# A change to a kernel

A Trainium2 kernel in Tile for eight cores. Each change is traced through the code before it is run; then its result is given, and at the end why.

## The reference

~~~python
import numpy as np
import jax
import jax.numpy as jnp
def _softmax(x, axis=-1):
    return jax.nn.softmax(x, axis=axis)
def _gelu(x):
    return jax.nn.gelu(x, approximate=True)
def _silu(x):
    return jax.nn.silu(x)
def _sigmoid(x):
    return jax.nn.sigmoid(x)
def _layernorm(x, axis=-1, eps=1e-05):
    m = jnp.mean(x, axis=axis, keepdims=True)
    v = jnp.var(x, axis=axis, keepdims=True)
    return (x - m) / jnp.sqrt(v + eps)
def _scatter_add(tgt, idx, src, axis=0):
    return tgt.at[idx].add(src)
def _segment_sum(src, seg, n):
    return jax.ops.segment_sum(src, seg, n)
kernel_name = 'mk_seq_preln_d1_jaxref_r8_322291'
def setup_float32(seed: int=0):
    np.random.seed(seed)
    _w = jnp.asarray
    def _L0_attn_setup():
        import jax, jax.numpy as jnp
        import numpy as np
        D_MODEL = 128
        NUM_HEADS = 16
        D_K = D_MODEL // NUM_HEADS
        MAX_LEN = 128
        BATCH = 8
        SEQ = 128
        key = jax.random.key(0)
        ks = jax.random.split(key, 12)
        s = 0.02
        inp = {'x': jax.random.normal(ks[0], (BATCH, SEQ, D_MODEL), dtype=jnp.float32), 'Wq': jax.random.normal(ks[1], (D_MODEL, D_MODEL), dtype=jnp.float32) * s, 'bq': jnp.zeros((D_MODEL,), dtype=jnp.float32), 'Wk': jax.random.normal(ks[2], (D_MODEL, D_MODEL), dtype=jnp.float32) * s, 'bk': jnp.zeros((D_MODEL,), dtype=jnp.float32), 'Wv': jax.random.normal(ks[3], (D_MODEL, D_MODEL), dtype=jnp.float32) * s, 'bv': jnp.zeros((D_MODEL,), dtype=jnp.float32), 'Wo': jax.random.normal(ks[4], (D_MODEL, D_MODEL), dtype=jnp.float32) * s, 'bo': jnp.zeros((D_MODEL,), dtype=jnp.float32), 'relative_k': jax.random.normal(ks[5], (2 * MAX_LEN - 1, D_K), dtype=jnp.float32), 'relative_v': jax.random.normal(ks[6], (2 * MAX_LEN - 1, D_K), dtype=jnp.float32)}
        return inp
    _L0_attn_in = _L0_attn_setup()
    def _L0_ffn_setup():
        import jax, jax.numpy as jnp
        import numpy as np
        TOP_K = 2
        def gelu(x):
            return jax.nn.gelu(x, approximate=False)
        key = jax.random.key(0)
        ks = jax.random.split(key, 6)
        B, L, D, H, E, S = (4, 256, 128, 256, 8, 2)
        sd = 0.02
        return {'x': jax.random.normal(ks[0], (B, L, D), dtype=jnp.float32), 'router_w': jax.random.normal(ks[1], (D, E), dtype=jnp.float32) * sd, 'router_b': jnp.zeros((E,), dtype=jnp.float32), 'w1': jax.random.normal(ks[2], (E, D, H), dtype=jnp.float32) * sd, 'b1': jnp.zeros((E, H), dtype=jnp.float32), 'w2': jax.random.normal(ks[3], (E, H, D), dtype=jnp.float32) * sd, 'b2': jnp.zeros((E, D), dtype=jnp.float32), 'sw1': jax.random.normal(ks[4], (S, D, H), dtype=jnp.float32) * sd, 'sb1': jnp.zeros((S, H), dtype=jnp.float32), 'sw2': jax.random.normal(ks[5], (S, H, D), dtype=jnp.float32) * sd, 'sb2': jnp.zeros((S, D), dtype=jnp.float32)}
    _L0_ffn_in = _L0_ffn_setup()
    _d = {'L0_attn_x': _L0_attn_in['x'], 'L0_attn_Wq': _L0_attn_in['Wq'], 'L0_attn_bq': _L0_attn_in['bq'], 'L0_attn_Wk': _L0_attn_in['Wk'], 'L0_attn_bk': _L0_attn_in['bk'], 'L0_attn_Wv': _L0_attn_in['Wv'], 'L0_attn_bv': _L0_attn_in['bv'], 'L0_attn_Wo': _L0_attn_in['Wo'], 'L0_attn_bo': _L0_attn_in['bo'], 'L0_attn_relative_k': _L0_attn_in['relative_k'], 'L0_attn_relative_v': _L0_attn_in['relative_v'], 'L0_ffn_router_w': _L0_ffn_in['router_w'], 'L0_ffn_router_b': _L0_ffn_in['router_b'], 'L0_ffn_w1': _L0_ffn_in['w1'], 'L0_ffn_b1': _L0_ffn_in['b1'], 'L0_ffn_w2': _L0_ffn_in['w2'], 'L0_ffn_b2': _L0_ffn_in['b2'], 'L0_ffn_sw1': _L0_ffn_in['sw1'], 'L0_ffn_sb1': _L0_ffn_in['sb1'], 'L0_ffn_sw2': _L0_ffn_in['sw2'], 'L0_ffn_sb2': _L0_ffn_in['sb2']}
    _x0 = _d['L0_attn_x']
    _d['L0_attn_x'] = jax.random.normal(jax.random.fold_in(jax.random.key(0), 1), (16, 512, 128), dtype=_x0.dtype)
    del _x0
    return _d
def reference_float32(L0_attn_x, L0_attn_Wq, L0_attn_bq, L0_attn_Wk, L0_attn_bk, L0_attn_Wv, L0_attn_bv, L0_attn_Wo, L0_attn_bo, L0_attn_relative_k, L0_attn_relative_v, L0_ffn_router_w, L0_ffn_router_b, L0_ffn_w1, L0_ffn_b1, L0_ffn_w2, L0_ffn_b2, L0_ffn_sw1, L0_ffn_sb1, L0_ffn_sw2, L0_ffn_sb2):
    def _L0_attn_ref(x, Wq, bq, Wk, bk, Wv, bv, Wo, bo, relative_k, relative_v):
        import jax, jax.numpy as jnp
        import numpy as np
        D_MODEL = 128
        NUM_HEADS = 16
        D_K = D_MODEL // NUM_HEADS
        MAX_LEN = 128
        BATCH = 8
        SEQ = 128
        B, L, D = x.shape
        H, dk = (NUM_HEADS, D_K)
        Q = (x @ Wq.T + bq).reshape(B, L, H, dk).transpose(0, 2, 1, 3)
        K = (x @ Wk.T + bk).reshape(B, L, H, dk).transpose(0, 2, 1, 3)
        V = (x @ Wv.T + bv).reshape(B, L, H, dk).transpose(0, 2, 1, 3)
        rel_pos = jnp.arange(L)[None, :] - jnp.arange(L)[:, None] + (MAX_LEN - 1)
        rel_k = relative_k[rel_pos]
        rel_v = relative_v[rel_pos]
        scale = 1.0 / np.sqrt(dk).astype(np.float32)
        scores = jnp.einsum('bhld,bhrd->bhlr', Q, K) * scale
        scores = scores + jnp.einsum('bhld,lrd->bhlr', Q, rel_k)
        attn = jax.nn.softmax(scores, axis=-1)
        out = jnp.einsum('bhlr,bhrd->bhld', attn, V)
        out = out + jnp.einsum('bhlr,lrd->bhld', attn, rel_v)
        out = out.transpose(0, 2, 1, 3).reshape(B, L, D)
        return out @ Wo.T + bo
    def _L0_ffn_ref(x, router_w, router_b, w1, b1, w2, b2, sw1, sb1, sw2, sb2):
        import jax, jax.numpy as jnp
        import numpy as np
        TOP_K = 2
        def gelu(x):
            return jax.nn.gelu(x, approximate=False)
        B, L, D = x.shape
        E = router_b.shape[0]
        S = sw1.shape[0]
        xf = x.reshape(-1, D)
        sh = gelu(jnp.einsum('nd,sdh->snh', xf, sw1) + sb1[:, None, :])
        shared_out = (jnp.einsum('snh,shd->nd', sh, sw2) + sb2.sum(0)) / S
        gates = xf @ router_w + router_b
        topv, topi = jax.lax.top_k(gates, TOP_K)
        probs = jax.nn.softmax(topv, axis=-1)
        comb = jnp.einsum('nke,nk->ne', jax.nn.one_hot(topi, E, dtype=xf.dtype), probs)
        h = gelu(jnp.einsum('nd,edh->enh', xf, w1) + b1[:, None, :])
        y = jnp.einsum('enh,ehd->end', h, w2) + b2[:, None, :]
        moe_out = jnp.einsum('ne,end->nd', comb, y)
        return (shared_out + moe_out).reshape(B, L, D)
    x = L0_attn_x
    x = x + _L0_attn_ref(_layernorm(x, axis=-1), L0_attn_Wq, L0_attn_bq, L0_attn_Wk, L0_attn_bk, L0_attn_Wv, L0_attn_bv, L0_attn_Wo, L0_attn_bo, L0_attn_relative_k, L0_attn_relative_v)
    x = x + _L0_ffn_ref(_layernorm(x, axis=-1), L0_ffn_router_w, L0_ffn_router_b, L0_ffn_w1, L0_ffn_b1, L0_ffn_w2, L0_ffn_b2, L0_ffn_sw1, L0_ffn_sb1, L0_ffn_sw2, L0_ffn_sb2)
    return x
_drawn_inputs = setup_float32
def setup_float32(seed=0):
    import zlib
    import numpy as np
    out = dict(_drawn_inputs(seed))
    spreads = {'L0_attn_bq': (0.0, 0.703),
     'L0_attn_bk': (0.0, 0.8),
     'L0_attn_bv': (0.0, 0.358),
     'L0_attn_bo': (0.0, 0.1),
     'L0_ffn_router_b': (0.0, 0.1),
     'L0_ffn_b1': (0.0, 0.688),
     'L0_ffn_b2': (0.0, 0.1),
     'L0_ffn_sb1': (0.0, 0.689),
     'L0_ffn_sb2': (0.0, 0.1)}
    factors = {'L0_attn_Wk': 8.0, 'L0_attn_Wv': 8.0}
    for name, (base, spread) in spreads.items():
        noise = np.random.default_rng([zlib.crc32(name.encode()), seed]).standard_normal(out[name].shape)
        drawn = base * np.exp(spread * noise) if base else spread * noise
        out[name] = jnp.asarray(drawn.astype(out[name].dtype))
    for name, factor in factors.items():
        out[name] = (out[name] * factor).astype(out[name].dtype)
    return out
def setup_inputs():
    return {k: jnp.asarray(v).astype(jnp.bfloat16) for k, v in setup_float32(0).items()}
def reference(**inputs):
    out = reference_float32(**{k: v.astype(jnp.float32) for k, v in inputs.items()})
    return jax.tree.map(lambda v: v.astype(jnp.bfloat16), out)
~~~

## The kernel

This version passes the check below. Parts that the changes do not touch are left out, as marked.

~~~python
import math
import concourse.bass as bass
from concourse import mybir
from concourse.masks import make_identity
BF = mybir.dt.bfloat16
F32 = mybir.dt.float32
ACT = mybir.ActivationFunctionType
ALU = mybir.AluOpType
AX = mybir.AxisListType
ENG = mybir.EngineType
OFF = 505
UW = 1024
# ... lines 13 to 18 left out
def kernel(tc, ins, outs):
    nc = tc.nc
    PE, DVE, SC, PL, SP = nc.tensor, nc.vector, nc.scalar, nc.gpsimd, nc.sync
    out = outs[0]
    x = ins["L0_attn_x"]
# ... lines 24 to 26 left out
    es = ExitStack()
    with es:
        cst = es.enter_context(tc.sbuf_pool(name="cst", bufs=1))
        dram = es.enter_context(tc.tile_pool(name="dram", bufs=1, space=bass.MemoryType.DRAM))
        apool = es.enter_context(tc.sbuf_pool(name="apool", bufs=8))
        fes = ExitStack()
        fr = fes.enter_context(tc.sbuf_pool(name="fr", bufs=1))
        es.enter_context(tc.manual_schedule(engines={ENG.PE, ENG.Activation, ENG.DVE, ENG.Pool}))
        def mm(o, l, r, start, stop=True):
            return PE.matmul(o, l, r, start=start, stop=stop, skip_group_check=True)
        rk, rv = ins["L0_attn_relative_k"], ins["L0_attn_relative_v"]
# ... lines 38 to 44 stand in the diff
        for hf in range(2):
# ... lines 46 to 57 stand in the diff
        DVE.memset(ones[:], 1.0)
        warm = cst.tile([128, 8], F32, name="warm")
        SC.activation(warm[:], ones[:], ACT.Exp)
        neghalf = cst.tile([128, 8], F32, name="neghalf")
        DVE.memset(neghalf[:], -0.5)
        euler = cst.tile([128, 8], F32, name="euler")
        DVE.memset(euler[:], math.e)
        ident = cst.tile([128, 128], BF, name="ident")
        make_identity(nc, ident[:])
        for c in range(2):
            DVE.memset(QL[:, c].rearrange("p l k b i -> p (l k b i)"), 0.0)
        wbase = 6 - 2 * q
        early = cst.tile([128, 4], BF, name="early")
        ql0 = QL[:, 0].rearrange("p l k b i -> p (l k b i)")
        DVE.tensor_copy(early[:, 0:1], ql0[:, bass.ds(wbase, 1)])
        DVE.tensor_copy(early[:, 1:2], ql0[:, bass.ds(q, 1)])
        extv = dram.tile([1024, 9], BF, name="extv")
        PL.dma_start(out=extv[0:129, 0:8], in_=rv[0:1, :].broadcast_to([129, 8]))
        PL.dma_start(out=extv[129:384, 0:8], in_=rv[:, :])
        PL.dma_start(out=extv[384:639, 0:8], in_=rv[:, :])
        PL.dma_start(out=extv[639:1024, 0:8], in_=rv[254:255, :].broadcast_to([385, 8]))
        PL.dma_start(out=extv[:, 8:9].rearrange("(p s) o -> p s o", p=128), in_=ones[:].unsqueeze(2))
        wbase = 6 - 2 * q
        maskh = cst.tile([128, 8], F32, name="maskh")
        DVE.tensor_reduce(maskh[:], ident[:].rearrange("p (f k d) -> p k f d", f=2, k=8), AX.XY, ALU.add)
        maskg = cst.tile([128, 4], F32, name="maskg")
        DVE.tensor_reduce(maskg[:], ident[:].rearrange("p (j g d) -> p g j d", j=4, g=4), AX.XY, ALU.add)
        selb = cst.tile([128, 8, 128], BF, name="selb")
        def build_selb():
            idv = ident[:].rearrange("p (f b k) -> p b f k", f=2, b=8)
            for b in range(8):
                PL.tensor_copy(selb[:, b, :].rearrange("p (m d) -> p m d", d=8).rearrange("p (f k) d -> p f k d", f=2),
                               idv[:, b].unsqueeze(3).broadcast_to([128, 2, 8, 8]))
        psS = es.enter_context(tc.psum_pool(name="psS", bufs=3))
        psA = es.enter_context(tc.psum_pool(name="psA", bufs=1))
        def ps2(dt=F32, n=1024):
            return psS.tile([128, n], dt, name="S")
        flip = [0]
        def ps1(dt=F32):
            flip[0] ^= 1
            return psA.tile([128, 512 if dt is F32 else 1024], dt, name="av" if flip[0] else "ar")
        wT = cst.tile([128, 4, 128], BF, name="wT")
        wc = fr.tile([128, 3, 128], BF, name="wc")
# ... lines 101 to 106 stand in the diff
        KT2 = cst.tile([128, 2, 8, 128], BF, name="KT2")
        V = cst.tile([128, 4, 8, 128], BF, name="V")
        xnTo = fr.tile([128, 4, 8, 16, 2], BF, name="xnTo")
        Qall = fr.tile([128, 4, 8, 32], BF, name="Qall")
        Qli = fr.tile([128, 3, 8, 8, 4], BF, name="Qli")
        Qd = dram.tile([3, 128, 256], BF, name="Qd")
        Qx = cst.tile([128, 8, 8, 128], BF, name="Qx")
# ... lines 114 to 116 left out
        def center(i):
            SC.activation(wj[:], wnat[:, i, :], ACT.Copy, scale=-1.0 / 128, accum_out=wnm[:, i:i + 1])
            SC.activation(wc[:, i, :], wnat[:, i, :], ACT.Identity, bias=wnm[:, i:i + 1])
        def bn(c, lo, hi):
            for i in range(lo, hi):
                DVE.bn_stats(stt[:, c, i, :], xt[:, c, i, :])
        def variance(pool, st, v, n, shape):
# ... lines 124 to 127 left out
            DVE.scalar_tensor_tensor(sv[:], st[(*at, 2)], 128e-5, st[(*at, 5)], ALU.add, ALU.add)
            DVE.scalar_tensor_tensor(d[:], d[:], 0.25, d[:], ALU.mult, ALU.mult)
            DVE.scalar_tensor_tensor(v, sv[:], 1.0 / 128, d[:], ALU.mult, ALU.add)
        def chunk_var(c, lo=0, hi=8):
            variance(fr, stt[:, c, lo:hi], var1[:, c, lo:hi], f"a{c}{lo}", [hi - lo])
            PL.tensor_tensor(rstd1[:, c, lo:hi], var1[:, c, lo:hi], neghalf[:, lo:hi], ALU.pow)
# ... lines 134 to 144 left out
        def own(c):
            DVE.tensor_copy(xnTo[:, c].unsqueeze(3), xnT[:, c].rearrange("p (b i q e) -> p b i q e", b=8, i=16, q=4)[:, :, :, bass.ds(q, 1), :])
        def qproj(c):
            p = ps1()
            mm(p[:, 0:256], wT[:, 1, :], xnTo[:, c].rearrange("p b i e -> p (b i e)"), True)
            DVE.tensor_scalar(Qall[:, c].rearrange("p b l -> p (b l)"), p[:, 0:256], bcol[:, 0:1], None, ALU.add)
        def kproj(c, hf, ev):
            p = ps1()
            mm(p[:, 0:512], wT[:, 0, :], xnT[:, c, 512 * hf:512 * hf + 512], True)
            ev(KT[:, c, 4 * hf:4 * hf + 4, :].rearrange("p b r -> p (b r)"), p[:, 0:512])
        def kt2(c):
            DVE.tensor_scalar(KT2[:, c - 2].rearrange("p b r -> p (b r)"), KT[:, c].rearrange("p b r -> p (b r)"), bcol[:, 1:2], None, ALU.add)
        def qx(eng, c, lo, hi):
            for k in range(lo, hi):
                if eng is SC:
                    SC.activation(Qx[:, k, :, 32 * c:32 * c + 32], Qall[:, c], ACT.Copy, scale=maskh[:, k:k + 1])
                else:
                    eng.tensor_scalar(Qx[:, k, :, 32 * c:32 * c + 32], Qall[:, c], maskh[:, k:k + 1], None, ALU.mult)
        def rowpos(l):
            return 16 * (l // 2) + 8 * (1 - l % 2)
        def ql(c):
            PL.tensor_copy(Qli[:, c - 1], Qall[:, c].rearrange("p b (i l) -> p l b i", l=8))
            SP.dma_start(out=Qd[c - 1], in_=Qli[:, c - 1].rearrange("p l b i -> p (l b i)"))
            qv = Qd[c - 1].rearrange("(f k d) (l m) -> f l d k m", f=2, k=8, l=8)
            for l in range(8):
                for f in range(2):
                    SP.dma_start(out=QL[64 * f + rowpos(l):64 * f + rowpos(l) + 8, c - 1, l].rearrange("p k b i -> p k (b i)"), in_=qv[f, l])
        def chunk_v(c, hf):
# ... lines 173 to 180 stand in the diff
        extkr = fr.tile([128, 2, 16, 8], BF, name="extkr")
        kd = dram.tile([8, 1024], BF, name="kd")
        DVE.tensor_copy(extkr[:, 0], rkn[:, 0, :].unsqueeze(1).broadcast_to([128, 16, 8]))
        DVE.tensor_copy(extkr[0:127, 1], rkn[0:127, 1, :].unsqueeze(1).broadcast_to([127, 16, 8]))
        cp = DVE.tensor_copy
        prk = ps1(BF)
        PE.transpose(prk[:, 0:128], extkr[:, 0].rearrange("p h d -> p (h d)"), ident[:])
# ... lines 188 to 193 stand in the diff
        chunk_var(0, 4, 8)
        DVE.tensor_copy(RkW[:, 384:639], prk[:, 0:255])
# ... lines 196 to 209 stand in the diff
        trans(0, 1, SC.copy)
        bn(1, 0, 3)
        DVE.tensor_copy(bcol[:, 1:2], RkW[:, 638:639])
# ... lines 213 to 244 stand in the diff
        rbb = cst.tile([128, 8], BF, name="rbb")
        b1n = cst.tile([20, 128], BF, name="b1n")
        b2n = cst.tile([10, 128], BF, name="b2n")
        SP.dma_start(out=b1n[0:4, :], in_=ins["L0_ffn_sb1"].rearrange("e (c h) -> (e c) h", c=2))
        SP.dma_start(out=b1n[4:20, :], in_=ins["L0_ffn_b1"].rearrange("e (c h) -> (e c) h", c=2))
        SP.dma_start(out=b2n[0:8, :], in_=ins["L0_ffn_b2"][:, :])
        SP.dma_start(out=b2n[8:10, :], in_=ins["L0_ffn_sb2"][:, :])
        def ffn_loads():
            SP.dma_start(out=w1[:, 0:2, :], in_=ins["L0_ffn_sw1"].rearrange("e d h -> d e h"))
            SP.dma_start(out=w2[:, 0:2], in_=ins["L0_ffn_sw2"].rearrange("e (c h) d -> h e c d", c=2))
            SP.dma_start(out=w1[:, 2:10, :], in_=ins["L0_ffn_w1"].rearrange("e d h -> d e h"))
            SP.dma_start(out=w2[:, 2:10], in_=ins["L0_ffn_w2"].rearrange("e (c h) d -> h e c d", c=2))
            SP.dma_start(out=rw[:], in_=ins["L0_ffn_router_w"][:, :])
            SP.dma_start(out=rbb[:], in_=row("L0_ffn_router_b").broadcast_to([128, 8]))
        xres = cst.tile([128, 4, 2, 128], F32, name="xres")
        ocs = [cst.tile([128, 8, 32], F32, name=f"oc{i}") for i in range(2)]
        ocn = cst.tile([128, 4, 2, 8, 16], BF, name="ocn")
        R = cst.tile([128, 128], F32, name="R")
        Rb = cst.tile([128, 128], BF, name="Rb")
        orel = cst.tile([128, 8, 32], BF, name="orel")
        OT = cst.tile([32, 8, 2, 8, 8], BF, name="OT")
        Ats = {}
        AVt = {}
        def pair(lb, c, s):
# ... lines 269 to 275 left out
            S = psS.tile([128, 2, 512], F32, name="S")
# ... lines 277 to 290 left out
            elif not skip:
                for g in range(2):
                    I = li0 // 8 + g
                    u0 = 128 * c - 32 * I + OFF
                    for f in range(2):
                        lo = 64 * f
                        mm(S[:, f, 256 * g:256 * g + 256], RkS[lo:lo + 64, u0:u0 + 128],
                           QL[lo:lo + 64, I // 4 - 1, :, :, 4 * bq:4 * bq + 4, I % 4].rearrange("p l k b -> p l b k"), False)
            SC.activation(A[:, 16 * lh:16 * lh + 16, :].rearrange("p l (f b m) -> p f l b m", f=2, b=2)[:, :, :, bq, :],
                          S[:].rearrange("p f (l m) -> p f l m", l=16), ACT.Exp)
        def av_part(lb, bq, c, alt=False):
            if c == 0:
                AVt[bq] = psS.tile([128, 4, 32, 4], F32, name="S") if alt else psA.tile([128, 4, 32, 4], F32, name="av")
            av = AVt[bq]
            A = Ats[(lb, c)][:].rearrange("p l (f b k) -> p f b l k", f=2, b=8)
            for b4 in range(4):
                b = 4 * bq + b4
                for j in range(4):
                    mm(av[32 * j:32 * j + 32, b4], V[:, c, b, 32 * j:32 * j + 32],
                       A[:, j // 2, b, :, 4 * (j % 2):4 * (j % 2) + 4], b4 == 0 and c == 0)
            if c == 3:
                o = ocs[lb % 2][:, 4 * bq:4 * bq + 4, :]
                DVE.tensor_scalar(o, av[:, :, :, 0], maskg[:, 0:1], None, ALU.mult)
                for g in range(1, 4):
                    DVE.scalar_tensor_tensor(o, av[:, :, :, g], maskg[:, g:g + 1], o, ALU.mult, ALU.add)
        def ar_part(lb, c, h):
            if c == 0 and h == 0:
                AVt["ar"] = psA.tile([128, 32, 9], F32, name="ar")
            ar = AVt["ar"]
            for l in range(16 * h, 16 * h + 16):
                kk = 128 * c - lstat(32 * lb + l) + OFF
                mm(ar[:, l, :], Ats[(lb, c)][:, l, :], RV[:, kk, :], l == 0 and c == 0)
            if c == 3 and h == 1:
                sl = slice(32 * lb, 32 * lb + 32)
                DVE.reciprocal(R[:, sl], ar[:, :, 8])
# ... lines 326 to 333 stand in the diff
            for f in range(2):
                DVE.tensor_copy(OT[:, :, f].rearrange("p b k d -> p d b k"), t1[:, :, f])
# ... lines 336 to 342 stand in the diff
            for b in range(8):
                PE.transpose(rel[:, 32 * b:32 * b + 32], OT[:, b].rearrange("p f k d -> p (f k d)"), ident[0:32, 0:32])
# ... lines 345 to 364 stand in the diff
            scale_x(PL, c, 6, 8)
        b1T = cst.tile([128, 20], F32, name="b1T")
        def bias1():
            p = ps1(BF)
            PE.transpose(p[:, 0:20], b1n[:], ident[0:20, 0:20])
            DVE.tensor_copy(b1T[:], p[:, 0:20])
        L = {}
# ... lines 372 to 377 stand in the diff
                              ("pr", [2, 8], F32), ("dif", [8], F32), ("vd", [8], F32), ("vs", [8], F32)):
                L[n] = lt.tile([128, *sh], dt, name=n)
            L["cT"] = lt.tile([10, 1024], BF, name="cT")
            PL.memset(L["cT"][:], 0.5)
            L["osb"] = [lt.tile([128, 2, 2, 128], BF, name=f"osb{i}") for i in range(2)]
# ... lines 383 to 389 stand in the diff
            t = slice(2 * lb, 2 * lb + 2)
            for e in range(2):
                DVE.bn_stats(st2[:, 2 * lb + e, :], x1[:, lb, e, :])
            DVE.tensor_tensor(d[:, t], st2[:, t, 1], st2[:, t, 4], ALU.subtract)
            DVE.scalar_tensor_tensor(sv[:, t], st2[:, t, 2], 128e-5, st2[:, t, 5], ALU.add, ALU.add)
            DVE.scalar_tensor_tensor(d[:, t], d[:, t], 0.25, d[:, t], ALU.mult, ALU.mult)
            DVE.scalar_tensor_tensor(v2[:, t], sv[:, t], 1.0 / 128, d[:, t], ALU.mult, ALU.add)
            PL.tensor_tensor(v2[:, t], v2[:, t], neghalf[:, 0:2], ALU.pow)
            DVE.tensor_tensor(m2[:, t], st2[:, t, 1], st2[:, t, 4], ALU.add)
            DVE.tensor_scalar_mul(m2[:, t], m2[:, t], 0.5)
        def post2d(lb):
            x1, xn2, v2, m2 = L["x1"], L["xn2"], L["v2"], L["m2"]
            for e in range(2):
# ... lines 403 to 416 stand in the diff
            for e in range(2):
                DVE.max(m8[:, 2 * lb + e, :], g[:, 2 * lb + e, :])
            DVE.tensor_tensor(dif[:, t], m8[:, t, 1], m8[:, t, 0], ALU.subtract)
            PL.tensor_tensor(dif[:, t], euler[:, 0:2], dif[:, t], ALU.pow)
        def post4d(lb):
            g, m8, dif, pr, sel, comb, combb = L["g"], L["m8"], L["dif"], L["pr"], L["sel"], L["comb"], L["combb"]
            t = slice(2 * lb, 2 * lb + 2)
            bc = [128, 2, 8]
            DVE.tensor_scalar(pr[:, 0, t], dif[:, t], 1.0, None, ALU.add)
            DVE.tensor_tensor(sel[:, t], g[:, t], m8[:, t, 0:1].broadcast_to(bc), ALU.is_ge)
            DVE.reciprocal(pr[:, 0, t], pr[:, 0, t])
            DVE.tensor_tensor(comb[:, t], g[:, t], m8[:, t, 1:2].broadcast_to(bc), ALU.is_ge)
            DVE.tensor_tensor(pr[:, 1, t], pr[:, 0, t], dif[:, t], ALU.mult)
            DVE.tensor_tensor(pr[:, 0, t], pr[:, 0, t], pr[:, 1, t], ALU.subtract)
            DVE.tensor_tensor(comb[:, t], comb[:, t], pr[:, 1, t].unsqueeze(2).broadcast_to(bc), ALU.mult)
            DVE.tensor_tensor(sel[:, t], sel[:, t], pr[:, 0, t].unsqueeze(2).broadcast_to(bc), ALU.mult)
# ... lines 433 to 439 stand in the diff
        hs = {}
        def ffn_h(hf, e):
            p = psS.tile([128, 2, 512], F32, name="S")
            h = L["hpool"].tile([128, 2, 512], BF, name="h")
            for c in range(2):
                mm(p[:, c, :], w1[:, e, 128 * c:128 * c + 128], L["xn2T"][:, 4 * hf:4 * hf + 4, :].rearrange("p t d -> p (t d)"), True)
            for c in range(2):
                SC.activation(h[:, c, :], p[:, c, :], ACT.Gelu, bias=b1T[:, 2 * e + c:2 * e + c + 1])
            hs[(hf, e)] = h
        ys = {}
        def ffn_y(hf, e):
            h = hs.pop((hf, e))
            x1, comb = L["x1"], L["comb"]
            if e != 1:
                ys[0] = psA.tile([128, 512], F32, name="av" if e % 2 == 0 else "ar")
            y = ys[0]
            for t in range(4):
                for c in range(2):
                    mm(y[:, 128 * t:128 * t + 128], h[:, c, 128 * t:128 * t + 128], w2[:, e, c, :], t == 0 and c == 0 and e != 1)
                if e == 1:
                    tt = 4 * hf + t
                    mm(y[:, 128 * t:128 * t + 128], L["cT"][:, 128 * tt:128 * tt + 128], b2n[:], False)
# ... lines 462 to 468 stand in the diff
                    DVE.scalar_tensor_tensor(o, y[:, 128 * t:128 * t + 128], comb[:, 4 * hf + t, e - 2:e - 1], ai, ALU.mult, ALU.add)
        ov = out.rearrange("(h b) (hf lb i q e) d -> hf h lb b i q (e d)", h=2, hf=2, lb=2, q=4, e=2)
        def gather(hf):
            every, osb = L["every"][hf], L["osb"][hf]
            with tc.collective(replica_groups=[list(range(8))], shared_outs=[every[:]], sems=1) as cc:
                (recv,) = cc.sems
                cc.remote_dma_broadcast_einops(every[:], osb[:].rearrange("p b e d -> p (b e d)"), remote_sem=recv, repeat="R p f -> S p R f")
                cc.wait_inc(recv, 16, acquire=[every[:]])
            for h in range(2):
                for lb in range(2):
                    SP.dma_start(out=ov[hf, h, lb], in_=every[:, 4 * h:4 * h + 4, 256 * lb:256 * lb + 256])
        def av(lb, bq, *cs):
            for c in cs:
                av_part(lb, bq, c)
        def ar(lb, *us):
            for u in us:
                ar_part(lb, u // 2, u % 2)
# ... lines 486 to 547 stand in the diff
        def P(lb, j):
            for n in (2 * j, 2 * j + 1):
                if lb < 3:
                    pair(lb, n // 4, n % 4)
# ... lines 552 to 564 stand in the diff
        P(1, 4)
        av(0, 1, 2, 3)
        P(1, 5)
        ar(0, 2, 3)
        P(1, 6)
        ar(0, 4, 5)
        P(1, 7)
        ar(0, 6, 7)
        open_late()
        P(2, 0)
# ... lines 575 to 630 stand in the diff
        av(3, 1, 3)
# ... lines 632 to 675 stand in the diff
~~~

## The check

Each version is built for the chip and then run in the instruction-level simulator with its race detector on. The run must end, and the outputs must be finite and agree with the reference within bounds. A version can fail by a data race, a semaphore race, a deadlock, NaN or inf, wrong values, a read of memory that it has not written, or a refusal by the build. The simulator fills memory that was never written with NaN and refuses most reads of bytes that still belong to an earlier tile. Tile gives a tile its slot at its first write; tiles of one tag take their slots in the order in which the code first writes them, while other ready work may be reordered; a deadlock over slots is found when the kernel is built.

## Change 1, to the kernel above

~~~diff
--- before.py
+++ after.py
@@ -38,7 +38,7 @@
         xt = fr.tile([128, 4, 8, 128], BF, name="xt")
         xv = x.rearrange("b (c p) d -> c p b d", p=128)
         wnat = fr.tile([128, 4, 128], BF, name="wnat")
-        brow = cst.tile([1, 128], BF, name="brow")
+        brow = cst.tile([2, 128], BF, name="brow")
         rkn = fr.tile([128, 2, 8], BF, name="rkn")
         def row(n):
             return ins[n].rearrange("(o d) -> o d", o=1)
@@ -46,12 +46,13 @@
             SP.dma_start(out=xt[:, 0, 4 * hf:4 * hf + 4], in_=xv[0, :, 4 * hf:4 * hf + 4])
         SC.dma_start(out=rkn[:, 0, :], in_=rk[0:128, :])
         SC.dma_start(out=rkn[0:127, 1, :], in_=rk[128:255, :])
+        SC.dma_start(out=wnat[:, 2, :], in_=ins["L0_attn_Wv"][:, :])
         SP.dma_start(out=wnat[:, 0, :], in_=ins["L0_attn_Wk"][:, :])
         SP.dma_start(out=wnat[:, 1, :], in_=ins["L0_attn_Wq"][:, :])
         SP.dma_start(out=brow[0:1, :], in_=row("L0_attn_bq"))
+        SP.dma_start(out=brow[1:2, :], in_=row("L0_attn_bv"))
         for c in range(1, 4):
             SP.dma_start(out=xt[:, c], in_=xv[c])
-        SP.dma_start(out=wnat[:, 2, :], in_=ins["L0_attn_Wv"][:, :])
         SP.dma_start(out=wnat[:, 3, :], in_=ins["L0_attn_Wo"][:, :])
         QL = cst.tile([128, 3, 8, 8, 8, 4], BF, name="QL")
         ones = cst.tile([128, 8], BF, name="ones")
@@ -101,6 +102,8 @@
         wnm = fr.tile([128, 3], F32, name="wnm")
         wj = fr.tile([128, 128], BF, name="wj")
         bcol = cst.tile([128, 2], F32, name="bcol")
+        bvt = cst.tile([128, 128], BF, name="bvt")
+        bob2 = cst.tile([128, 128], F32, name="bob2")
         xn = fr.tile([128, 4, 8, 128], BF, name="xn")
         xnT = fr.tile([128, 4, 1024], BF, name="xnT")
         KT = cst.tile([128, 4, 8, 128], BF, name="KT")
@@ -173,8 +176,7 @@
             p = ps1()
             for i in range(4):
                 mm(p[:, 128 * i:128 * i + 128], xnT[:, c, 512 * hf + 128 * i:512 * hf + 128 * i + 128], wT[:, 2, :], i == 0)
-            DVE.tensor_tensor(V[:, c, 4 * hf:4 * hf + 4, :], p[:, 0:512].rearrange("p (t d) -> p t d", d=128),
-                              bvb[:].unsqueeze(1).broadcast_to([128, 4, 128]), ALU.add)
+            DVE.tensor_copy(V[:, c, 4 * hf:4 * hf + 4, :].rearrange("p t d -> p (t d)"), p[:, 0:512])
         RkW = fr.tile([128, 1024], BF, name="RkW")
         RkT = cst.tile([128, 1024], BF, name="RkT")
         RkS = cst.tile([128, 1024], BF, name="RkS")
@@ -188,6 +190,7 @@
         PE.transpose(prk[:, 128:255], extkr[0:127, 1].rearrange("p h d -> p (h d)"), ident[0:127, 0:127])
         center(0)
         center(1)
+        center(2)
         bn(0, 0, 4)
         chunk_var(0, 0, 4)
         bn(0, 4, 8)
@@ -196,14 +199,16 @@
         PL.tensor_copy(RkW[:, 129:384], RkW[:, 384:639])
         PL.tensor_copy(RkW[:, 0:129], RkW[:, 384:385].broadcast_to([128, 129]))
         PL.tensor_copy(RkW[:, 639:1024], RkW[:, 638:639].broadcast_to([128, 385]))
+        PL.tensor_copy(RkT[:, 0:1018], RkW[:, bass.ds(wbase, 1018)])
         pw = ps1(BF)
         for i in range(2):
             PE.transpose(pw[:, 128 * i:128 * i + 128], wc[:, i, :], ident[:])
-        PE.transpose(pw[:, 256:257], brow[:], ident[0:1, 0:1])
+        PE.transpose(pw[:, 256:258], brow[:], ident[0:2, 0:2])
         scale_x(DVE, 0, 0, 4)
         DVE.tensor_scalar(wT[:, 0, :], pw[:, 0:128], SCALE, None, ALU.mult)
         DVE.tensor_copy(wT[:, 1, :], pw[:, 128:256])
         DVE.tensor_copy(bcol[:, 0:1], pw[:, 256:257])
+        DVE.tensor_copy(bvt[:], pw[:, 257:258].broadcast_to([128, 128]))
         scale_x(DVE, 0, 4, 6)
         scale_x(SC, 0, 6, 8)
         trans(0, 0, cp)
@@ -213,32 +218,29 @@
         own(0)
         kproj(0, 0, SC.copy)
         qproj(0)
-        DVE.tensor_copy(RkT[:, 0:1018], RkW[:, bass.ds(wbase, 1018)])
-        qx(DVE, 0, 0, 5)
+        qx(DVE, 0, 0, 4)
         qx(SC, 0, 5, 8)
+        qx(PL, 0, 4, 5)
         kproj(0, 1, SC.copy)
         bn(1, 3, 8)
         chunk_var(1)
-        PL.memset(QL[:, 2].rearrange("p l k b i -> p (l k b i)"), 0.0)
         SP.dma_start(out=kd[:, :], in_=RkW[0:8, :])
         for lh in range(4):
             ksrc = kd[:, bass.ds(wbase + (24 - 8 * lh), 993)]
             for f in range(2):
                 SP.dma_start(out=RkS[64 * f + 16 * lh:64 * f + 16 * lh + 16, 25:1017],
                              in_=bass.AP(ksrc.tensor, ksrc.offset, [[1, 2], [1024, 8], [1, 992]]))
-        bvb = cst.tile([128, 128], BF, name="bvb")
-        SP.dma_start(out=bvb[:], in_=row("L0_attn_bv").broadcast_to([128, 128]))
         RV = cst.tile([128, KW, 9], BF, name="RV")
+        bob = cst.tile([128, 128], BF, name="bob")
+        SP.dma_start(out=bob[:], in_=row("L0_attn_bo").broadcast_to([128, 128]))
         vsrc = extv[bass.ds(wbase, KW + 127), :]
         SP.dma_start(out=RV[:].rearrange("p k d -> p (k d)"), in_=bass.AP(vsrc.tensor, vsrc.offset, [[9, 128], [1, KW * 9]]))
         def late_loads():
-            bob = cst.tile([128, 128], BF, name="bob")
-            SP.dma_start(out=bob[:], in_=row("L0_attn_bo").broadcast_to([128, 128]))
             xo = fr.tile([128, 4, 256], BF, name="xo")
             xov = x.rearrange("b (lb i q e) d -> lb b i q (e d)", lb=4, q=4, e=2)
             for lb in range(4):
                 SP.dma_start(out=xo[:, lb, :].rearrange("p (o f) -> p o f", o=1), in_=xov[lb][:, :, bass.ds(q, 1), :])
-            return bob, xo
+            return xo
         w1 = cst.tile([128, 10, 256], BF, name="w1")
         w2 = cst.tile([128, 10, 2, 128], BF, name="w2")
         rw = cst.tile([128, 8], BF, name="rw")
@@ -326,8 +328,15 @@
                 DVE.tensor_tensor(orel[:].rearrange("p d l -> p l d"), ar[:, :, 0:8],
                                   R[:, sl].unsqueeze(2).broadcast_to([128, 32, 8]), ALU.mult)
                 DVE.tensor_copy(Rb[:, sl], R[:, sl])
+        chain = {"n": 0}
+        def cps(dt):
+            if "S" not in chain:
+                return psS.tile([128, 1024 if dt is F32 else 2048], dt, name="S")
+            chain["n"] ^= 1
+            p = chain["S"][:, chain["n"]]
+            return p if dt is F32 else p.bitcast(BF)
         def t1_part(lb, alt=False):
-            t1 = (psS.tile([128, 2048], BF, name="S")[0:32, 0:1024].rearrange("p (d f b k) -> p d f b k", d=8, f=2, b=8) if alt
+            t1 = (cps(BF)[0:32, 0:1024].rearrange("p (d f b k) -> p d f b k", d=8, f=2, b=8) if alt
                   else psA.tile([32, 8, 2, 8, 8], BF, name="ar"))
             for d in range(8):
                 PE.transpose(t1[:, d].rearrange("p f b k -> p (f b k)"), orel[:, d, :], ident[:])
@@ -336,7 +345,7 @@
         def t2_part(lb, alt=False):
             sl = slice(32 * lb, 32 * lb + 32)
             oc = ocs[lb % 2]
-            t2 = psS.tile([128, 1024], F32, name="S") if alt else psA.tile([128, 512], F32, name="ar")
+            t2 = cps(F32) if alt else psA.tile([128, 512], F32, name="ar")
             rel = t2[:, 256:384].bitcast(BF)
             for b in range(8):
                 mm(t2[:, 32 * b:32 * b + 32], selb[:, b, :], Rb[:, sl], b == 0)
@@ -345,20 +354,21 @@
             DVE.tensor_tensor(oc[:], oc[:], t2[:, 0:256].rearrange("p (b l) -> p b l", b=8), ALU.mult)
             DVE.tensor_tensor(ocn[:, lb].rearrange("p e b i -> p b i e"), oc[:].rearrange("p b (i e) -> p b i e", e=2),
                               rel.rearrange("p (b i e) -> p b i e", b=8, e=2), ALU.add)
-        def vproj(c):
-            chunk_v(c, 0)
-            chunk_v(c, 1)
         def wv2():
             p = ps1(BF)
             PE.transpose(p[:, 0:128], wc[:, 2, :], ident[:])
             PE.transpose(p[:, 128:256], wnat[:, 3, :], ident[:])
             DVE.tensor_copy(wT[:, 2:4, :].rearrange("p a b -> p (a b)"), p[:, 0:256])
+        def out_bias():
+            p = ps1()
+            mm(p[:, 0:128], bvt[:], wT[:, 3, :], True)
+            DVE.tensor_tensor(bob2[:], p[:, 0:128], bob[:], ALU.add)
         hold = {}
         def xo_load():
-            hold["bob"], hold["xo"] = late_loads()
+            hold["xo"] = late_loads()
         def residual():
             PL.tensor_tensor(xres[:], hold["xo"][:].rearrange("p b (e d) -> p b e d", e=2),
-                             hold["bob"][:].unsqueeze(1).unsqueeze(1).broadcast_to([128, 4, 2, 128]), ALU.add)
+                             bob2[:].unsqueeze(1).unsqueeze(1).broadcast_to([128, 4, 2, 128]), ALU.add)
             PL.tensor_scalar(w2[:, 0:2], w2[:, 0:2], 0.5, None, ALU.mult)
         def norm_x(c):
             scale_x(DVE, c, 0, 6)
@@ -372,6 +382,7 @@
         def open_late():
             fes.close()
             lt = es.enter_context(tc.sbuf_pool(name="lt", bufs=1, reuse_waits="tile"))
+            L["tpool"] = es.enter_context(tc.sbuf_pool(name="tpool", bufs=3, reuse_waits="tile"))
             L["hpool"] = es.enter_context(tc.sbuf_pool(name="hpool", bufs=7, reuse_waits="tile"))
             for n, sh, dt in (("x1", [4, 2, 128], F32), ("xn2", [8, 128], BF), ("xn2T", [8, 128], BF), ("comb", [8, 8], F32), ("combb", [8, 8], BF),
                               ("st2", [8, 6], F32), ("v2", [8], F32), ("m2", [8], F32), ("g", [8, 8], F32), ("m8", [8, 8], F32), ("sel", [8, 8], F32),
@@ -383,7 +394,7 @@
             L["every"] = [lt.tile([128, 8, 512], BF, name=f"every{i}") for i in range(2)]
         def post1(lb):
             x1, st2, v2, m2, d, sv = L["x1"], L["st2"], L["v2"], L["m2"], L["vd"], L["vs"]
-            p = ps2()
+            p = cps(F32)
             for e in range(2):
                 mm(p[:, 128 * e:128 * e + 128], ocn[:, lb, e].rearrange("p b i -> p (b i)"), wT[:, 3, :], e == 0)
             DVE.tensor_tensor(x1[:, lb], p[:, 0:256].rearrange("p (e d) -> p e d", e=2), xres[:, lb], ALU.add)
@@ -403,14 +414,14 @@
                 i = 2 * lb + e
                 DVE.tensor_scalar(xn2[:, i, :], x1[:, lb, e, :], m2[:, i:i + 1], v2[:, i:i + 1], ALU.subtract, ALU.mult)
         def post2t(lb):
-            p = ps2(BF, 2048)
+            p = cps(BF)
             for e in range(2):
                 PE.transpose(p[:, 128 * e:128 * e + 128], L["xn2"][:, 2 * lb + e, :], ident[:])
             DVE.tensor_copy(L["xn2T"][:, 2 * lb:2 * lb + 2, :].rearrange("p t d -> p (t d)"), p[:, 0:256])
         def post3(lb):
             g, m8, dif = L["g"], L["m8"], L["dif"]
             t = slice(2 * lb, 2 * lb + 2)
-            p = ps2()
+            p = cps(F32)
             for e in range(2):
                 mm(p[:, 8 * e:8 * e + 8], L["xn2T"][:, 2 * lb + e, :], rw[:], e == 0)
             DVE.tensor_tensor(g[:, t], p[:, 0:16].rearrange("p (t e) -> p t e", t=2), rbb[:].unsqueeze(1).broadcast_to([128, 2, 8]), ALU.add)
@@ -433,7 +444,7 @@
             DVE.tensor_tensor(comb[:, t], comb[:, t], sel[:, t], ALU.add)
             DVE.tensor_copy(combb[:, t], comb[:, t])
         def post4t(lb):
-            p = ps2(BF, 2048)
+            p = cps(BF)
             for e in range(2):
                 PE.transpose(p[0:8, 128 * e:128 * e + 128], L["combb"][:, 2 * lb + e, :], ident[:])
             DVE.tensor_copy(L["cT"][0:8, 256 * lb:256 * lb + 256], p[0:8, 0:256])
@@ -462,7 +473,12 @@
             a = x1[:, 2 * hf:2 * hf + 2]
             if e == 1:
                 DVE.tensor_tensor(a, a, y[:].rearrange("p (b e d) -> p b e d", b=2, e=2), ALU.add)
-            elif e > 1:
+            elif 1 < e < 8:
+                tmp = L["tpool"].tile([128, 2, 2, 128], F32, name="tmp")
+                DVE.tensor_tensor(tmp[:].rearrange("p b e d -> p (b e) d"), y[:].rearrange("p (t d) -> p t d", t=4),
+                                  comb[:, 4 * hf:4 * hf + 4, e - 2:e - 1].broadcast_to([128, 4, 128]), ALU.mult)
+                PL.tensor_tensor(a, a, tmp[:], ALU.add)
+            elif e >= 8:
                 for t in range(4):
                     ai = x1[:, 2 * hf + t // 2, t % 2, :]
                     o = ai if e < 9 else L["osb"][hf][:, t // 2, t % 2, :]
@@ -486,62 +502,58 @@
         def P0(*ns):
             for n in ns:
                 pair(0, n // 4, n % 4)
-        bn(2, 0, 4)
-        P0(0)
+        bn(2, 0, 8)
+        P0(0, 1, 2, 3)
         norm_x(1)
+        chunk_var(2)
         trans(1, 0, cp)
         trans(1, 1, cp)
-        P0(1)
-        bn(2, 4, 8)
-        chunk_var(2)
         kproj(1, 0, cp)
-        P0(2)
         kproj(1, 1, cp)
+        P0(4, 5)
         own(1)
-        P0(3)
         qproj(1)
         ql(1)
+        norm_x(2)
         bn(3, 0, 4)
-        norm_x(2)
-        P0(4)
+        P0(6)
         trans(2, 0, cp)
         trans(2, 1, cp)
+        kproj(2, 0, cp)
+        kproj(2, 1, cp)
+        kt2(2)
         bn(3, 4, 8)
         chunk_var(3)
-        P0(5)
-        kproj(2, 0, cp)
-        P0(6)
-        kproj(2, 1, cp)
-        kt2(2)
+        PL.memset(QL[:, 2].rearrange("p l k b i -> p (l k b i)"), 0.0)
         own(2)
-        P0(7)
+        P0(7, 8)
+        qproj(2)
+        ql(2)
         norm_x(3)
+        P0(9)
         trans(3, 0, cp)
         trans(3, 1, cp)
-        P0(8)
-        qproj(2)
-        ql(2)
         kproj(3, 0, cp)
         kproj(3, 1, cp)
         kt2(3)
-        P0(9)
         own(3)
-        center(2)
-        P0(10)
+        P0(10, 11)
         qproj(3)
+        ql(3)
         qx(DVE, 1, 0, 8)
-        ql(3)
-        P0(11)
+        build_selb()
         wv2()
-        P0(12)
-        build_selb()
-        vproj(0)
-        P0(13)
         xo_load()
         ffn_loads()
+        P0(12)
+        chunk_v(0, 0)
+        P0(13)
+        chunk_v(1, 0)
         P0(14)
-        vproj(1)
+        chunk_v(2, 0)
         P0(15)
+        chunk_v(3, 0)
+        out_bias()
         for c in (2, 3):
             qx(PL, c, 0, 8)
         residual()
@@ -552,13 +564,15 @@
                 else:
                     pair(lb, (n % 8) // 2, 2 * (n % 2) + n // 8)
         P(1, 0)
-        vproj(2)
-        vproj(3)
-        bias1()
+        chunk_v(0, 1)
+        chunk_v(1, 1)
         av(0, 0, 0, 1)
         P(1, 1)
         av(0, 0, 2, 3)
         P(1, 2)
+        chunk_v(2, 1)
+        chunk_v(3, 1)
+        bias1()
         ar(0, 0, 1)
         P(1, 3)
         av(0, 1, 0, 1)
@@ -575,56 +589,56 @@
         av(1, 0, 0, 1)
         t1_part(0)
         P(2, 1)
+        t2_part(0)
         av(1, 0, 2, 3)
         P(2, 2)
-        t2_part(0)
+        ar(1, 0, 1)
+        P(2, 3)
+        post1(0)
         av(1, 1, 0, 1)
-        P(2, 3)
+        post2d(0)
+        P(2, 4)
+        post2t(0)
         av(1, 1, 2, 3)
-        P(2, 4)
-        ar(1, 0, 1)
-        post1(0)
         P(2, 5)
+        post3(0)
         ar(1, 2, 3)
-        post2d(0)
         P(2, 6)
-        post2t(0)
+        post4d(0)
         ar(1, 4, 5)
         P(2, 7)
-        post3(0)
+        post4t(0)
         ar(1, 6, 7)
         P(3, 0)
         av(2, 0, 0, 1)
         t1_part(1)
-        post4d(0)
         P(3, 1)
         t2_part(1)
         av(2, 0, 2, 3)
         P(3, 2)
-        post4t(0)
-        av(2, 1, 0, 1)
-        ar(2, 0)
+        ar(2, 0, 1)
         P(3, 3)
         post1(1)
-        av(2, 1, 2, 3)
-        ar(2, 1, 2)
+        av(2, 1, 0, 1, 2, 3)
+        post2d(1)
         P(3, 4)
-        ar(2, 3, 4, 5)
-        post2d(1)
+        post2t(1)
+        ar(2, 2, 3, 4)
         P(3, 5)
-        post2t(1)
+        post3(1)
+        ar(2, 5, 6, 7)
         av(3, 0, 0, 1)
-        ar(2, 6, 7)
         P(3, 6)
-        post3(1)
+        post4d(1)
         av(3, 0, 2, 3)
+        t1_part(2, alt=True)
         ar(3, 0, 1)
         P(3, 7)
-        t1_part(2, alt=True)
-        post4d(1)
+        post4t(1)
         ar(3, 2, 3, 4)
         av(3, 1, 0, 1, 2)
         SC.activation(warm[:], ones[:], ACT.Gelu)
+        chain["S"] = psS.tile([128, 2, 512], F32, name="S")
         ffn_h(0, 0)
         ffn_h(0, 1)
         ar(3, 5, 6, 7)
@@ -632,44 +646,42 @@
         t2_part(2, alt=True)
         ffn_h(0, 2)
         t1_part(3, alt=True)
-        post4t(1)
         post1(2)
         ffn_h(0, 3)
         ffn_y(0, 0)
+        ffn_y(0, 1)
         t2_part(3, alt=True)
+        post2d(2)
         ffn_h(0, 4)
-        post2d(2)
+        ffn_y(0, 2)
         post1(3)
-        ffn_y(0, 1)
+        ffn_h(0, 5)
         post2t(2)
-        ffn_h(0, 5)
+        ffn_y(0, 3)
         post2d(3)
-        ffn_y(0, 2)
+        ffn_h(0, 6)
         post3(2)
-        ffn_h(0, 6)
+        ffn_y(0, 4)
+        ffn_h(0, 7)
         post2t(3)
-        ffn_y(0, 3)
+        ffn_y(0, 5)
         post4d(2)
+        ffn_h(0, 8)
         post3(3)
-        ffn_h(0, 7)
-        ffn_y(0, 4)
+        ffn_y(0, 6)
+        ffn_h(0, 9)
+        post4t(2)
+        ffn_y(0, 7)
         post4d(3)
-        ffn_h(0, 8)
-        post4t(2)
-        ffn_y(0, 5)
+        ffn_h(1, 0)
+        ffn_y(0, 8)
+        ffn_h(1, 1)
         post4t(3)
-        ffn_h(0, 9)
-        ffn_y(0, 6)
-        ffn_h(1, 0)
-        ffn_y(0, 7)
-        ffn_h(1, 1)
-        ffn_y(0, 8)
-        ffn_h(1, 2)
         ffn_y(0, 9)
         gather(0)
-        ffn_h(1, 3)
+        ffn_h(1, 2)
         for e in range(10):
+            if e + 3 < 10:
+                ffn_h(1, e + 3)
             ffn_y(1, e)
-            if e + 4 < 10:
-                ffn_h(1, e + 4)
         gather(1)
~~~

### Trace

1. Hunks in order.
   - `brow` grows to [2,128] and takes `bv` in row 1; the `wnat[:, 2]` load moves to the SC queue.
   - New `bvt` (bf16) and `bob2` (F32) in `cst`.
   - `chunk_v` becomes a plain copy from PSUM; `center(2)` moves early.
   - `RkT` is copied by PL with `bass.ds(wbase, 1018)`; the transpose fills `pw[:, 256:258]`.
   - `qx` for chunk 0 is split 4/1/3 over DVE/PL/SC; the `QL[:, 2]` memset moves; `bvb` goes; `bob` loads earlier.
   - `cps` and `chain` replace `ps2` and direct `psS` tiles; `out_bias` is new.
   - `tpool` (3 bufs) is new; experts 2 to 7 go through `tmp` and a PL add.
   - The schedule is reordered.

2. Bias algebra. `bvt[k, m] = bv[k]`, and `mm(p[:, 0:128], bvt[:], wT[:,3,:], True)` gives sum over k of bv[k]·WoT[k,n] in every row, which is bv@Wo.T. Attention rows sum to one after division by `ar[:, :, 8]`, so a V bias adds exactly bv before the Wo product. `bob2` adds bo, and `residual` uses `bob2`. The value is unchanged up to rounding.

3. Who writes those bytes? `brow` rows 0 and 1 come from two SP DMAs; the transpose takes [2,128] against `ident[0:2, 0:2]` and yields two bf16 columns. The Trainium skill's PSUM page says narrow transposes write two slots as one aligned word: columns 256 and 257 start at byte 512, an aligned pair. The read of column 257 at byte 514 is element-aligned, which that page allows. `wT[:, 3]` is filled by `wv2`, and `bob` by DMA; both precede `out_bias`, which precedes `residual`. Closed.

4. `center(2)` reads `wnat[:, 2]`, loaded on the SC queue before it; `wc[:, 2]` exists before `wv2`. `wj` is only scratch for `accum_out`, rewritten in ACT order.

5. PL `RkT` copy: the source ends at column at most 6+1018=1024, in range. The three preceding PL copies and the DVE copy fill all 1024 columns of `RkW`. Both operands are SBUF, legal for Pool, and each core reads its own partitions. `q` comes from a left-out line; DVE and SP already use it as a dynamic offset, and nothing printed restricts it from Pool.

6. `qx` chunk 0: k 0–3 DVE, 4 PL, 5–7 SC, all eight. The `QL[:, 2]` memset on PL precedes `ql(3)`, which writes index 2 by DMA; Tile orders that overlap.

7. V halves by hand. `av(0,0,0,1)` reads b 0–3 of c 0,1, written by `chunk_v(0,0)` and `chunk_v(1,0)`. `av(0,0,2,3)` follows `chunk_v(2,0)` and `(3,0)`. `av(0,1,0,1)` reads b 4–7 from `chunk_v(0,1)`, `(1,1)`, and `av(0,1,2,3)` follows `(2,1)`, `(3,1)`. All stand before `open_late` closes `fr`, which holds `xnT`.

8. Key chunks: `P0(4,5)` is c=1, after both `kproj(1,*)`; `P0(7,8)` reaches c=2 after `kt2(2)`; `P0(12)` is c=3 after `kt2(3)`. Normalising chunk 1 follows `chunk_var(1)`, chunk 2 follows `chunk_var(2)`, and chunk 3 follows `chunk_var(3)`.

9. Does a `ps1` in the middle of AV work wait for ever? `chunk_v(2,1)`, `chunk_v(3,1)` and `bias1` stand after `av(0,0,2,3)` evacuated "av" and before `ar(0,0,1)` opens "ar", so both slots are free. `t1_part(0)` and `t2_part(0)` use "ar" between `ar(0,6,7)` and `ar(1,0,1)`. `t1_part(1)` and `t2_part(1)` lie between `ar(1,6,7)` and `ar(2,0,1)`. `av(2,1,…)` ends before `av(3,0,0,1)`. `A` tiles: 8 slots, and lb=3's first write follows the last `ar(1)` and `av(1)` read. No forward wait.

10. Chain slot. `psS` has three slots of two banks. `ffn_h(0,0)` and `ffn_h(0,1)` write first, then `t2_part(2)` first writes the chain tile, which holds one slot to `post4t(3)`. Later `ffn_h` tiles rotate over two, each freed by its Gelu, earlier in code. No later `psS` user needs a third slot.

11. Chain banks: `n` toggles, so a use meets the use two earlier in its 2 KiB bank. `t2_part(2)` takes 1, `t1_part(3)` 0, `post1(2)` 1, `t2_part(3)` 0. PE overwrites after the DVE read, by tracked same-tile order; Tile also serializes two engines in one bank. `b == 0` or `e == 0` starts each matmul group, clearing bits. The BF view is 1024 wide, exactly `0:1024`. `OT` of lb 2 is read by `t2_part(2)` before `t1_part(3)` rewrites it.

12. Post and FFN order. `ffn_y(0,1)` reads `cT` columns 0–511, lb 0 and 1; `post4t(1)` follows `P(3,7)` and precedes it. `ffn_h(1,0)` reads lb 2,3 of `xn2T`, after `post2t(3)`; `ffn_y(1,1)` follows `post4t(3)`. `hs` peaks near four or five of 7. In the last loop, e=0 issues h(1,3), e=6 issues h(1,9), e=9 reads it. "av" and "ar" are free of attention before `ffn_y(0,0)`.

13. `tmp`: DVE reads `y` in PSUM and broadcast `comb` (one PSUM input); PL adds two SBUF tiles, legal. e=8 on DVE reads `x1` after the PL add of e=7, by Tile's tracking; e=9 writes `osb`. Three slots rotate.

14. Space after `open_late`, in bytes per partition, with small tiles rounded to 32. `KW` is inferred as 890, since OFF=505 and the largest index is 384+505. `cst`:
   - QL 12288, KT 8192, KT2 4096, V 8192, Qx 16384: 49152.
   - RkT and RkS 4096, RV 16032, w1 and w2 10240: 30368.
   - xres 4096, oc 2048, ocn 2048, OT 2048, selb 2048, wT 1024: 13312.
   - bvt 256, bob2 512, bob, ident, brow, b1n, b2n 1280, R, Rb, orel 1280, small ones 416: 3744.
   
   Total 96576. `apool` is 8×8192=65536, `lt` 30240, `hpool` 14336, `tpool` 6144. The sum is 212832 against about 208 KiB: it fits with almost nothing to spare. Left-out lines 114 to 116 may hold a tile; the statistics seem to be `fr` scratch, which is closed by then.

15. No step forces a failure. The riskiest place is the space margin, closed by 212832 against about 208 KiB but only on the printed tiles; next is the PL dynamic offset. Riskiest new access: the alternating chain bank, closed by tracked order and the two remaining slots. The forecast is that it builds and agrees, with a build refusal over space as the main alternative.

Verdict before the run: it passes the check (chance of passing: 69 in 100).

### Result

The version passed the check.

## Why change 1 passed

A near version gave wrong values:

~~~text
AssertionError: relative error 2.311925e-02 > 2e-2
assert 0.023119251763642445 < 0.02
~~~

From that version to this one:

~~~diff
--- before.py
+++ after.py
@@ -474,10 +474,10 @@
             if e == 1:
                 DVE.tensor_tensor(a, a, y[:].rearrange("p (b e d) -> p b e d", b=2, e=2), ALU.add)
-            elif e < 8:
+            elif 1 < e < 8:
                 tmp = L["tpool"].tile([128, 2, 2, 128], F32, name="tmp")
                 DVE.tensor_tensor(tmp[:].rearrange("p b e d -> p (b e) d"), y[:].rearrange("p (t d) -> p t d", t=4),
                                   comb[:, 4 * hf:4 * hf + 4, e - 2:e - 1].broadcast_to([128, 4, 128]), ALU.mult)
                 PL.tensor_tensor(a, a, tmp[:], ALU.add)
-            else:
+            elif e >= 8:
                 for t in range(4):
                     ai = x1[:, 2 * hf + t // 2, t % 2, :]
~~~

The place where the near version breaks is the branch on `e` in `ffn_y`. For `e == 0` nothing may be added to `x1`. That pass only opens the group in `ys[0]`, and `e == 1` continues in the same tile (`if e != 1:` allocates) and adds the finished shared sum once through `DVE.tensor_tensor(a, a, ...)`. In the passing version `elif 1 < e < 8:` and `elif e >= 8:` both skip `e == 0`.

In the near version `elif e < 8:` also catches `e == 0`; the other values of `e` take the same branches in both, so `e == 0` is the whole difference. There `comb[:, ..., e - 2:e - 1]` becomes `-2:-1`, likely column 6 of 8 by Python's slice rule. The unfinished output of shared expert 0, weighted by that column, is added to `x1`, and the full sum comes on top at `e == 1`. The column is written before each such read: `post4d(0)` and `post4d(1)` precede `ffn_y(0, 0)`, and `post4d(2)` and `post4d(3)` precede `ffn_y(1, 0)`. So everything stays finite, and the message reports only 2.311925e-02 against the bound 2e-2. The rule, that each term enters `x1` exactly once, comes from the reference and the code.

The trace in hindsight. Step 13 came nearest: it cleared the `tmp` path for operands, order and slots, and step 1 states "experts 2 to 7", but neither tested the guard at `e` = 0, the case the near run shows to matter. Step 14 recounts to 212832 against about 208 KiB, with almost no margin; it rested on an inferred `KW` of 890, an inferred `A` tile of 8192 bytes and left-out lines 114 to 116, and the pass settles that the build fits. Step 9 rested on the left-out `A` allocation. Step 12's "four or five" live `h` tiles recounts to four. The pass also settles for the simulator, not for a chip, the Pool copy at a dynamic offset and the alternating chain banks.

To carry over. When a final branch of a loop over experts is split or widened, run the first index through every condition, and check that an iteration which only opens an accumulation still adds nothing, above all where an index such as `e - 2` turns negative yet stays a legal slice.
